# A change to a kernel

A Trainium2 kernel in Tile for eight cores. Each change is traced through the code before it is run; then its result is given, and at the end why.

## The inputs

From the reference program:

~~~python
kernel_name = 'mk_sandwich_d1_jaxref_r4_9dda8c'
~~~

The reference program's inputs, by name, type and shape, before any split over the cores:

~~~text
L0_attn_x: bfloat16 [1, 4096, 256]
L0_attn_ln1_g: bfloat16 [256]
L0_attn_ln1_b: bfloat16 [256]
L0_attn_ln2_g: bfloat16 [256]
L0_attn_ln2_b: bfloat16 [256]
L0_attn_att_mix_k: bfloat16 [1, 1, 256]
L0_attn_att_mix_v: bfloat16 [1, 1, 256]
L0_attn_att_mix_r: bfloat16 [1, 1, 256]
L0_attn_time_decay: bfloat16 [256]
L0_attn_time_first: bfloat16 [256]
L0_attn_Wk: bfloat16 [256, 256]
L0_attn_Wv: bfloat16 [256, 256]
L0_attn_Wr: bfloat16 [256, 256]
L0_attn_Wo: bfloat16 [256, 256]
L0_attn_ffn_mix_k: bfloat16 [1, 1, 256]
L0_attn_ffn_mix_r: bfloat16 [1, 1, 256]
L0_attn_Wk_ffn: bfloat16 [1024, 256]
L0_attn_Wr_ffn: bfloat16 [256, 256]
L0_attn_Wv_ffn: bfloat16 [256, 1024]
L0_ffn_w1s: bfloat16 [256, 1024]
L0_ffn_w2s: bfloat16 [256, 1024]
L0_ffn_w3s: bfloat16 [1024, 256]
L0_ffn_W1: bfloat16 [8, 256, 1024]
L0_ffn_W2: bfloat16 [8, 256, 1024]
L0_ffn_W3: bfloat16 [8, 1024, 256]
L0_ffn_Wg: bfloat16 [256, 8]
~~~

## The kernel

This version passes the check below. Parts that the changes do not touch are left out, as marked.

~~~python
import numpy as np
import ml_dtypes
import concourse.bass as bass
import concourse.tile as tile
from concourse import mybir
from concourse.libnrt import PhysicalAddress, get_dma_mask_from_physical, logical_to_physical_core_id
F32 = mybir.dt.float32
BF16 = mybir.dt.bfloat16
FP16 = mybir.dt.float16
AF = mybir.ActivationFunctionType
OP = mybir.AluOpType
AX = mybir.AxisListType
NCORES = 8
T = 512
C = 256
FF = 1024
NE = 8
CAP = 96
SL = NE * CAP
ST = CAP + 1
BIG = 1.0e30
def input_shard_spec():
    return {}
def _tables():
    tab = np.zeros((NCORES, 24), np.float32)
# ... lines 26 to 30 left out
        tab[c, 16] = m
        tab[c, 17] = (m - 1.0) * BIG
    cf = np.zeros((128, 513 + 32 + 32 + 8 + 32), np.float32)
    cf[:, 0:513] = np.arange(513, dtype=np.float32)[None]
    cf[:, 513:545] = np.tile(np.arange(8, dtype=np.float32) * ST, 4)[None]
    cf[:, 545:577] = np.tile(8.0 - np.arange(8, dtype=np.float32), 4)[None]
    cf[:, 577:585] = np.arange(128, dtype=np.float32)[:, None] + np.arange(8, dtype=np.float32)[None] * ST
    cf[:, 585:593] = np.arange(8, dtype=np.float32)[None] * ST + CAP
    idf = np.eye(128, dtype=np.float32)
    cb = np.zeros((128, 386), np.float32)
    cb[:, 0:128] = np.eye(128)
# ... lines 42 to 49 left out
def kernel(tc, ins, outs):
    nc = tc.nc
    ET = mybir.EngineType
    FB_ENG = (ET.Activation, ET.PE, ET.DVE, ET.SP, ET.Pool)
    SKIP = "a count of 512 tokens"
    nc.scalar.preload_act_table_set("natural_log_exp_and_others")
    I = {k.replace("L0_", "").replace("attn_", ""): v[tuple(slice(None) for _ in v.shape)] for k, v in ins.items()}
# ... lines 57 to 59 left out
    V, S, G, PE = nc.vector, nc.scalar, nc.gpsimd, nc.tensor
    SYNC = mybir.DependencyInfo(mybir.DependencyClass.Sync, mybir.DependencyReason.DATA)
    NOSYNC = mybir.DependencyInfo(mybir.DependencyClass.NoSync, mybir.DependencyReason.DATA)
# ... lines 63 to 70 left out
    with ExitStack() as es:
# ... lines 72 to 75 left out
        p1 = es1.enter_context(tc.sbuf_pool(name="p1", bufs=1))
        esA = ExitStack()
        raww = esA.enter_context(tc.sbuf_pool(name="raww", bufs=1))
        def t(shape, dt=F32, name=None, pool=cst, **k):
            return pool.tile(shape, dt, name=name, **k)
        xb = t([128, 4, C], BF16, "xb")
        nc.sync.dma_start(out=xb[:], in_=xin[bass.ds(pid * T, T), :].rearrange("(i p) c -> p i c", p=128))
        prA = t([5, C], BF16, "prA")
# ... lines 84 to 86 left out
        raw = {}
# ... lines 88 to 95 left out
        idb, trib, oneb, anti = cb[:, 0:128], cb[:, 128:256], cb[:, 256:384], cb[0:2, 384:386]
        tab = t([128, 24], F32, "tab")
# ... lines 98 to 102 left out
        cf = t([128, 617], F32, "cf")
        nc.sync.dma_start(out=cf[:], in_=d_cf[:])
        for n in ["Wo", "Wr_ffn"]:
            raw[n] = t([128, 2, C], BF16, "raw" + n, raww)
            nc.sync.dma_start(out=raw[n][:], in_=I[n].rearrange("(h p) c -> p h c", p=128))
        raw["Wk_ffn"] = t([128, 8, C], BF16, "rawWkf", raww)
        nc.sync.dma_start(out=raw["Wk_ffn"][:], in_=I["Wk_ffn"].rearrange("(h p) c -> p h c", p=128))
        raw["Wv_ffn"] = t([128, 2, FF], BF16, "rawWvf", raww)
        nc.sync.dma_start(out=raw["Wv_ffn"][:], in_=I["Wv_ffn"].rearrange("(h p) c -> p h c", p=128))
        wg = t([128, 2, NE], BF16, "wg")
        nc.sync.dma_start(out=wg[:], in_=I["ffn_Wg"].rearrange("(h p) e -> p h e", p=128))
        ch = t([128, SL + 256], FP16, "ch")
        nc.sync.dma_start(out=ch[:], in_=d_ch[:])
        iotaj = cf[:, 0:513]
        ectab, wt8, slotid, ovid = cf[:, 513:545], cf[:, 545:577], cf[:, 577:585], cf[:, 585:593]
# ... lines 118 to 120 left out
        w1, w2, w3 = [], [], []
        def loadw(e, pool, after=None):
            a = t([128, 2, FF], BF16, f"w1_{e}", pool)
            b = t([128, 2, FF], BF16, f"w2_{e}", pool)
            c = t([128, 8, C], BF16, f"w3_{e}", pool)
            s1 = I["ffn_w1s"] if e == 0 else I["ffn_W1"][e - 1]
            s2 = I["ffn_w2s"] if e == 0 else I["ffn_W2"][e - 1]
            s3 = I["ffn_w3s"] if e == 0 else I["ffn_W3"][e - 1]
            for d in (nc.sync.dma_start(out=a[:], in_=s1.rearrange("(h p) f -> p h f", p=128)),
                      nc.sync.dma_start(out=b[:], in_=s2.rearrange("(h p) f -> p h f", p=128)),
                      nc.sync.dma_start(out=c[:], in_=s3.rearrange("(h p) c -> p h c", p=128))):
                if after is not None:
                    tc.add_manual_dep(d.ins, after.ins.name, SYNC, reason="the exchange goes first")
            w1.append(a); w2.append(b); w3.append(c)
        for e in range(2):
            loadw(e, wts)
        neghalf = t([128, 8], F32, "neghalf")
        V.memset(neghalf[:], -0.5)
        epsc = t([128, 4], F32, "epsc")
        V.memset(epsc[:, 0:1], 1e-5)
        V.memset(epsc[:, 1:2], 1e-10)
        V.memset(epsc[:, 2:3], 43.0)
        x0 = t([128, 4, C], F32, "x0", p1)
        x0h = t([1, C], F32, "x0h", p1)
        x1 = t([128, 4, C], F32, "x1", p1)
        x1h = t([1, C], F32, "x1h", p1)
        with es1:
            ps1 = es1.enter_context(tc.psum_pool(name="ps1", bufs=1))
            wk = esA.enter_context(tc.sbuf_pool(name="wk", bufs=1))
            tmp = esA.enter_context(tc.sbuf_pool(name="tmp", bufs=2))
            MK, MV, GN1, BN1, MR, TD, TF, GN2, BN2, FK, FR = range(11)
            prm = t([128, 2, 16], F32, "prm")
            omx = t([128, 2, 16], F32, "omx")
            def P(n, h):
                return prm[:, h, n:n + 1]
            def params(src, n0, n):
                p = ps1.tile([128, 512], BF16, name="pp_ps", tag="tr", bufs=3)
                for h in range(2):
                    PE.transpose(p[:, h * 16:h * 16 + n], src[:, h * 128:(h + 1) * 128], idb[0:n, 0:n])
                V.tensor_copy(prm[:, :, n0:n0 + n], p[:, 0:32].rearrange("p (h n) -> p h n", h=2)[:, :, 0:n])
                V.tensor_scalar(omx[:, :, n0:n0 + n], prm[:, :, n0:n0 + n], -1.0, 1.0, OP.mult, OP.add)
            st = t([128, 5, 6], F32, "st", wk)
            mv = t([128, 5, 2], F32, "mv", wk)
            V.memset(mv[:], 1.0)
            for i in range(4):
# ... lines 166 to 175 left out
            V.scalar_tensor_tensor(nb1[:], mv[:, 0:4, 0], -1.0, rs1[:, 0:4], OP.mult, OP.mult)
            S.activation(lnv[:, 4:5], mv[:, 4, 1:2], AF.Ln, bias=epsc[:, 1:2], scale=1.0 + 1e-5)
            S.activation(rs1[:, 4:5], lnv[:, 4:5], AF.Exp, scale=-0.5)
            xn = t([128, 4, C], BF16, "xn", wk)
            xnh = t([2, C], BF16, "xnh", wk)
            for i in (0, 1, 2):
                V.tensor_scalar(xn[:, i, :], xb[:, i, :], mv[:, i, 0:1], rs1[:, i:i + 1], OP.subtract, OP.mult)
            S.activation(xn[:, 3, :], xb[:, 3, :], AF.Identity, bias=nb1[:, 3:4], scale=rs1[:, 3:4])
            V.tensor_scalar(xnh[:], xh[:], mv[0:2, 4, 0:1], rs1[0:2, 4:5], OP.subtract, OP.mult)
            params(prA, 0, 5)
            xnT = t([128, 2, 514], BF16, "xnT", wk)
            tails = ps1.tile([128, 16], F32, name="tails", tag="tail")
            for h in range(2):
                p = ps1.tile([128, 512], BF16, name="xnTp", tag="tr", bufs=3)
# ... lines 190 to 195 left out
                else:
                    V.tensor_scalar(xnT[:, h, 2:514], p[:], P(GN1, h), P(BN1, h), OP.mult, OP.add)
            for h in range(2):
                V.tensor_scalar(xnT[:, h, 0:2], tails[:, 8 + 2 * h:10 + 2 * h], P(GN1, h), P(BN1, h), OP.mult, OP.add)
            V.tensor_scalar(xnT[:, :, 0:2], xnT[:, :, 0:2], tab[:, 16:17], None, OP.mult)
            WA, WB = {}, {}
            def transw(n, mixn):
                p = ps1.tile([128, 2, C], BF16, name="wtp", tag="tr", bufs=3)
                for cc in range(2):
                    for dd in range(2):
                        PE.transpose(p[:, cc, dd * 128:(dd + 1) * 128], raw[n][:, dd, cc * 128:(cc + 1) * 128], idb)
                if mixn is None:
                    w = t([128, 2, C], BF16, "T" + n, p1)
                    V.tensor_copy(w[:], p[:])
                    return w, None
                a = t([128, 2, C], BF16, "A" + n, p1)
                b = t([128, 2, C], BF16, "B" + n, p1)
                for cc in range(2):
                    S.activation(a[:, cc, :], p[:, cc, :], AF.Copy, scale=prm[:, cc, mixn:mixn + 1])
                    V.tensor_scalar(b[:, cc, :], p[:, cc, :], omx[:, cc, mixn:mixn + 1], None, OP.mult)
                return a, b
            for n, m in [("Wk", MK), ("Wv", MV)]:
                WA[n], WB[n] = transw(n, m)
            params(prB, TD, 6)
            ewp = t([128, 2], F32, "ewp")
            wdec = t([128, 2], F32, "wdec")
# ... lines 222 to 228 left out
            def proj(n, h, tcol):
                p = ps1.tile([128, 512], F32, name="pj", tag="pj", bufs=4)
                ds_ = slice(h * 128, (h + 1) * 128)
                k = 0
                for W, off in ((WA[n], 2), (WB[n], 1)):
                    for cc in range(2):
                        PE.matmul(p[:], lhsT=W[:, cc, ds_], rhs=xnT[:, cc, off:off + 512], start=k == 0, stop=k == 3)
                        k += 1
                k = 0
                for W, off in ((WA[n], 1), (WB[n], 0)):
                    for cc in range(2):
                        PE.matmul(tails[:, tcol:tcol + 1], lhsT=W[:, cc, ds_], rhs=xnT[:, cc, off:off + 1], start=k == 0, stop=k == 3, skip_group_check=True)
                        k += 1
                return p
# ... lines 243 to 246 left out
            for h in range(2):
                p = proj("Wv", h, 2 + h)
                S.copy(vS[:, h, 1:513], p[:])
                V.tensor_copy(vS[:, h, 0:1], tails[:, 2 + h:3 + h])
            ppS = t([128, 2, 513], F32, "ppS", wk)
            aaS = t([128, 2, 513], BF16, "aaS", wk)
            bbS = t([128, 2, 513], BF16, "bbS", wk)
            V.memset(ppS[:, :, 0:1], -BIG)
            V.memset(aaS[:, :, 0:1], 0.0)
            V.memset(bbS[:, :, 0:1], 0.0)
            st6 = t([128, 6], F32, "st6", wk)
            d0s = []
            for h in range(2):
# ... lines 260 to 271 left out
            for h in range(2):
                d0, m1, m2, ek, ekv = d0s[h]
                V.tensor_tensor(ekv[:, 0:512], ek[:, 0:512], vS[:, h, 0:512], OP.mult)
                V.tensor_tensor_scan(bbS[:, h, 1:513], m2[:, 0:512], ek[:, 0:512], 0.0, OP.mult, OP.add)
                V.tensor_tensor_scan(aaS[:, h, 1:513], m2[:, 0:512], ekv[:, 0:512], 0.0, OP.mult, OP.add)
                G.tensor_copy(st6[:, h * 3 + 2:h * 3 + 3], ppS[:, h, 512:513])
                G.tensor_copy(st6[:, h * 3 + 1:h * 3 + 2], bbS[:, h, 512:513])
                V.tensor_copy(st6[:, h * 3:h * 3 + 1], aaS[:, h, 512:513])
            stp = ps1.tile([6, 128], F32, name="stp", tag="tail")
            PE.transpose(stp[:], st6[:], idf[:])
            V.tensor_copy(mine[:], stp[:])
            with tc.collective(replica_groups=groups, shared_outs=[every[:]], sems=1) as cc:
                (recv,) = cc.sems
                inc = cc.remote_dma_broadcast_einops(every[:], mine[:], remote_sem=recv, repeat="R p f -> S p R f")
                cc.wait_inc(recv, inc, acquire=[every[:]])
            WA["Wr"], WB["Wr"] = transw("Wr", MR)
            wj = t([128, 2, 513], F32, "wj", wk)
            wco = t([128, 2, 8], F32, "wco", wk)
            for h in range(2):
                G.tensor_scalar(wj[:, h, :], iotaj, wdec[:, h:h + 1], None, OP.mult)
                V.scalar_tensor_tensor(wco[:, h, :], tab[:, 0:8], wdec[:, h:h + 1], tab[:, 8:16], OP.mult, OP.add)
            for i in range(4):
# ... lines 294 to 298 left out
            for h in range(2):
                G.tensor_tensor(wj[:, h, :], ppS[:, h, :], wj[:, h, :], OP.subtract)
                p = proj("Wr", h, 4 + h)
                S.activation(rS[:, h, 1:513], p[:], AF.Relu, bias=epsc[:, 2:3])
                S.activation(rS[:, h, 0:1], tails[:, 4 + h:5 + h], AF.Relu, bias=epsc[:, 2:3])
            yl, qs, sr = [], [], []
            for h in range(2):
                d0, m3, ld, ed, num = d0s[h]
# ... lines 307 to 315 left out
                q = d0
                G.tensor_tensor(q[:], wj[:, h, :], ld[:], OP.add)
                s_ = t([128, 513], BF16, "sr", tmp)
                S.activation(rS[:, h, :], rS[:, h, :], AF.Exp, scale=-1.0, bias=epsc[:, 2:3])
                S.activation(rS[:, h, :], rS[:, h, :], AF.Ln, bias=1.0)
                S.activation(s_[:], rS[:, h, :], AF.Exp, scale=-1.0)
                y_ = t([128, 513], BF16, "yl", tmp)
                V.tensor_tensor(y_[:], num[:], rd[:], OP.mult)
                yl.append(y_); qs.append(q); sr.append(s_)
            WoT, _ = transw("Wo", None)
            WA["Wr_ffn"], WB["Wr_ffn"] = transw("Wr_ffn", FR)
            WkfT = t([128, 2, FF], BF16, "WkfT", p1)
            WvfT = t([128, 8, C], BF16, "WvfT", p1)
            for cc_ in range(2):
                p = ps1.tile([128, FF], BF16, name="wtp2", tag="tr", bufs=3)
                for f in range(8):
                    PE.transpose(p[:, f * 128:(f + 1) * 128], raw["Wk_ffn"][:, f, cc_ * 128:(cc_ + 1) * 128], idb)
                S.copy(WkfT[:, cc_, :], p[:])
            for g in range(2):
                p = ps1.tile([128, 4, C], BF16, name="wtp3", tag="tr", bufs=3)
                for f in range(4):
                    for dd in range(2):
                        PE.transpose(p[:, f, dd * 128:(dd + 1) * 128], raw["Wv_ffn"][:, dd, (g * 4 + f) * 128:(g * 4 + f + 1) * 128], idb)
                V.tensor_copy(WvfT[:, g * 4:(g + 1) * 4, :], p[:])
            gb = t([128, 2, 6], F32, "gb")
            for k, m in enumerate((prm, omx)):
                G.tensor_tensor(gb[:, :, 2 * k], m[:, :, FK], prm[:, :, GN2], OP.mult)
                G.tensor_tensor(gb[:, :, 2 * k + 1], m[:, :, FK], prm[:, :, BN2], OP.mult)
            wgs = ps1.tile([128, NE], F32, name="wgs", tag="tail")
            for h in range(2):
                PE.matmul(wgs[:], lhsT=oneb, rhs=wg[:, h, :], start=h == 0, stop=h == 1)
# ... lines 347 to 349 left out
            evT = ps1.tile([128, 8, 6], F32, name="evT", tag="tail")
            for r in range(8):
                PE.transpose(evT[:, r, :], every[:, r, :], idf[0:6, 0:6])
            ev4 = evT[:].rearrange("p r (h s) -> p s h r", h=2)
            Et = t([128, 2, 8], F32, "Et", wk)
            got = V.tensor_tensor(Et[:], ev4[:, 2], wco[:], OP.add)
            for e in range(2, 7):
                loadw(e, wts, got)
# ... lines 358 to 363 left out
            GAB = t([128, 2, 2, 8], F32, "GAB", wk)
# ... lines 365 to 391 left out
            ln2v = t([128, 5], F32, "ln2v", wk)
            xn2 = t([128, 4, C], BF16, "xn2", wk)
            xn2h = t([1, C], BF16, "xn2h", wk)
            pl_after = []
            for i in (-1, 0, 1, 2, 3):
                n = 1 if i < 0 else 128
                p = ps1.tile([n, C], F32, name="ao", tag="pj", bufs=4)
                js = slice(0, 1) if i < 0 else slice(1 + i * 128, 1 + (i + 1) * 128)
                for d in range(2):
                    PE.matmul(p[:], lhsT=rw[:, d, js], rhs=WoT[:, d, :], start=d == 0, stop=d == 1)
# ... lines 402 to 407 left out
                S.activation(ln2v[0:n, k:k + 1], mv2[0:n, k, 1:2], AF.Ln, bias=epsc[0:n, 0:1])
                pl_after.append(S.activation(rs2[0:n, k:k + 1], ln2v[0:n, k:k + 1], AF.Exp, scale=-0.5))
                if i >= 0:
                    V.scalar_tensor_tensor(nb2[:, k:k + 1], mv2[:, k, 0:1], -1.0, rs2[:, k:k + 1], OP.mult, OP.mult)
                    S.activation(xn2[:, i, :], x1[:, i, :], AF.Identity, bias=nb2[:, k:k + 1], scale=rs2[:, k:k + 1])
                else:
                    V.tensor_scalar(xn2h[:], x1h[:], mv2[0:1, 4, 0:1], rs2[0:1, 4:5], OP.subtract, OP.mult)
            pl = S.preload_act_table_set("gelu_and_others")
            for x_ in pl_after:
                tc.add_manual_dep(pl.ins, x_.ins.name, NOSYNC, reason="table order")
            x2T = t([128, 2, 513], BF16, "x2T", wk)
            xA = t([128, 2, 512], BF16, "xA", wk)
            xB = t([128, 2, 513], BF16, "xB", wk)
            xk2 = t([128, 2, 512], BF16, "xk2", wk)
            pts = []
            for h in range(2):
                p = ps1.tile([128, 514], BF16, name="x2p", tag="tr", bufs=3)
                hs = slice(h * 128, (h + 1) * 128)
                PE.transpose(p[:, 0:1], xn2h[:, hs], idb[0:1, 0:1])
                for i in range(4):
                    PE.transpose(p[:, 2 + i * 128:2 + (i + 1) * 128], xn2[:, i, hs], idb)
                pts.append(p)
            for h in range(2):
                p = pts[h]
                V.tensor_scalar(xB[:, h, 1:513], p[:, 2:514], gb[:, h, 2:3], gb[:, h, 3:4], OP.mult, OP.add)
                V.tensor_scalar(xB[:, h, 0:1], p[:, 0:1], gb[:, h, 2:3], gb[:, h, 3:4], OP.mult, OP.add)
                V.tensor_scalar(xB[:, h, 0:1], xB[:, h, 0:1], tab[:, 16:17], None, OP.mult)
                S.activation(xA[:, h, :], p[:, 2:514], AF.Identity, bias=gb[:, h, 1:2], scale=gb[:, h, 0:1])
                V.tensor_tensor(xk2[:, h, :], xA[:, h, :], xB[:, h, 0:512], OP.add)
            for h in range(2):
                p = pts[h]
                if h == 0:
                    S.activation(x2T[:, h, 1:513], p[:, 2:514], AF.Identity, bias=P(BN2, h), scale=P(GN2, h))
                else:
                    V.tensor_scalar(x2T[:, h, 1:513], p[:, 2:514], P(GN2, h), P(BN2, h), OP.mult, OP.add)
                V.tensor_scalar(x2T[:, h, 0:1], p[:, 0:1], P(GN2, h), P(BN2, h), OP.mult, OP.add)
                V.tensor_scalar(x2T[:, h, 0:1], x2T[:, h, 0:1], tab[:, 16:17], None, OP.mult)
            kfT = t([128, 8, 512], BF16, "kfT", wk)
            for f in range(8):
                p = ps1.tile([128, 512], F32, name="kf", tag="pj", bufs=4)
                for cc_ in range(2):
                    PE.matmul(p[:], lhsT=WkfT[:, cc_, f * 128:(f + 1) * 128], rhs=xk2[:, cc_, :], start=cc_ == 0, stop=cc_ == 1)
                rl = t([128, 512], BF16, "rl", tmp)
# ... lines 451 to 453 left out
            for i in range(4):
                p = ps1.tile([128, C], F32, name="rr", tag="tr", bufs=3)
# ... lines 456 to 468 left out
            X = t([128, 4, C], F32, "X", act)
            hi = t([128, 4, C], BF16, "hi", act)
            hiT = t([128, 2, 512], BF16, "hiT", act)
            XT = t([128, 2, 512], F32, "XT", wk)
            lg = ps1.tile([128, 4, NE], F32, name="lg", tag="tail")
            def norm(src, k):
                V.bn_stats(st3[:, k, :], src)
                V.bn_aggr(mv3[:, k, :], st3[:, k, :])
                V.tensor_scalar(rs3[:, k:k + 1], mv3[:, k, 1:2], 1e-5, None, OP.add)
                G.tensor_tensor(rs3[:, k:k + 1], rs3[:, k:k + 1], neghalf[:, 0:1], OP.pow)
                V.scalar_tensor_tensor(nb3[:, k:k + 1], mv3[:, k, 0:1], -1.0, rs3[:, k:k + 1], OP.mult, OP.mult)
            for i in range(4):
                p2 = ps1.tile([128, C], F32, name="kvp", tag="pj", bufs=4)
                for f in range(8):
                    PE.matmul(p2[:], lhsT=kfT[:, f, i * 128:(i + 1) * 128], rhs=WvfT[:, f, :], start=f == 0, stop=f == 7)
                th = ths[i]
                V.scalar_tensor_tensor(th[:], th[:], 1.0, p2[:], OP.add, OP.mult)
                V.scalar_tensor_tensor(x2[:, i, :], th[:], 0.5, x1[:, i, :], OP.mult, OP.add)
                norm(x2[:, i, :], i)
                S.activation(x2[:, i, :], x2[:, i, :], AF.Identity, bias=nb3[:, i:i + 1], scale=rs3[:, i:i + 1])
                V.tensor_tensor(X[:, i, :], x2[:, i, :], xb[:, i, :], OP.add)
                px = ps1.tile([128, 2, 128], F32, name="xtp", tag="pj", bufs=4)
                for h in range(2):
                    PE.transpose(px[:, h, :], X[:, i, h * 128:(h + 1) * 128], idf[:])
                S.copy(XT[:, :, i * 128:(i + 1) * 128], px[:])
                for h in range(2):
                    PE.matmul(lg[:, i, :], lhsT=XT[:, h, i * 128:(i + 1) * 128], rhs=wgc[:, h, :], start=h == 0, stop=h == 1, skip_group_check=True)
                norm(X[:, i, :], 4 + i)
                S.activation(hi[:, i, :], X[:, i, :], AF.Identity, bias=nb3[:, 4 + i:5 + i], scale=rs3[:, 4 + i:5 + i])
                ph = ps1.tile([128, 2, 128], BF16, name="hlp", tag="tr", bufs=3)
# ... lines 499 to 509 left out
            cum = ps1.tile([128, 5, NE], F32, name="cum", tag="tail")
# ... lines 511 to 521 left out
        with ExitStack() as es2:
            ps2 = es2.enter_context(tc.psum_pool(name="ps2", bufs=1))
            mo = es2.enter_context(tc.sbuf_pool(name="mo", bufs=1, reuse_waits="tile"))
            for e in range(7, 9):
                loadw(e, mo)
            mt = es2.enter_context(tc.sbuf_pool(name="mt", bufs=3))
            yps = [ps2.tile([128, 2, C], F32, name=f"y{i}") for i in range(2)]
            def yt(i):
                return yps[i // 2][:, i % 2, :]
            hs_ = t([128, 8, 512], BF16, "hsh", mo)
            for f in range(8):
                p1 = ps2.tile([128, 512], F32, name="h1", tag="h", bufs=4)
                p2 = ps2.tile([128, 512], F32, name="h2", tag="h", bufs=4)
# ... lines 535 to 540 left out
            def dense_overflow(ev):
                for dst, key, pat in ((w1[0], "ffn_W1", "e (h p) f -> p e h f"), (w2[0], "ffn_W2", "e (h p) f -> p e h f"), (w3[0], "ffn_W3", "e (h p) c -> p e h c")):
                    nc.sync.dma_start(out=dst[:], in_=I[key].rearrange(pat, p=128)[:, bass.ds(ev, 1), :, :].squeeze(1))
                omk = t([128, 512], BF16, "omk", mt)
                V.tensor_scalar(omk[:], srow[:], ovid[:, bass.ds(ev, 1)], None, OP.is_equal)
                for f in range(8):
                    p1 = ps2.tile([128, 512], F32, name="o1", tag="h", bufs=4)
                    p2 = ps2.tile([128, 512], F32, name="o2", tag="h", bufs=4)
                    for p, w in ((p1, w1[0]), (p2, w2[0])):
                        for h in range(2):
                            PE.matmul(p[:], lhsT=w[:, h, f * 128:(f + 1) * 128], rhs=hiT[:, h, :], start=h == 0, stop=h == 1)
                    g1 = t([128, 512], BF16, "g1", mt)
                    S.activation(g1[:], p1[:], AF.Gelu)
                    V.tensor_tensor(g1[:], g1[:], omk[:], OP.mult)
                    V.tensor_tensor(hs_[:, f, :], g1[:], p2[:], OP.mult)
                for i in range(4):
                    for f in range(8):
                        PE.matmul(yt(i), lhsT=hs_[:, f, i * 128:(i + 1) * 128], rhs=w3[0][:, f, :], start=False, stop=False, skip_group_check=True)
# ... lines 559 to 564 left out
            srp = ps2.tile([128, 512], F32, name="srp", tag="ms")
            PE.matmul(srp[:], lhsT=oneh, rhs=dg[:].rearrange("p i f -> p (i f)"), start=True, stop=True)
            srow = t([128, 512], FP16, "srow", mo)
            S.copy(srow[:], srp[:])
            PT = t([128, NE, 512], BF16, "PT", mo)
            for e in range(NE):
                V.tensor_scalar(PT[0:CAP, e, :], srow[0:CAP, :], slotid[0:CAP, e:e + 1], None, OP.is_equal)
            xg = t([128, 2, SL], BF16, "xg", mo)
            HSL = SL // 2
            for h in range(2):
                for z in range(2):
                    p = ps2.tile([128, HSL], F32, name="gp", tag="h", bufs=4)
# ... lines 577 to 582 left out
            for i in range(4):
                for f in range(8):
                    PE.matmul(yt(i), lhsT=hs_[:, f, i * 128:(i + 1) * 128], rhs=w3[0][:, f, :], start=f == 0 and i % 2 == 0, stop=False, skip_group_check=True)
            ye = t([128, NE, C], BF16, "ye", mo)
            for e in range(NE):
                es_ = slice(e * CAP, (e + 1) * CAP)
                he = t([128, 8, CAP], BF16, "he", mt)
                for g in range(2):
                    p1 = ps2.tile([128, 4, CAP], F32, name="e1", tag="h", bufs=4)
                    p2 = ps2.tile([128, 4, CAP], F32, name="e2", tag="h", bufs=4)
                    for p, w in ((p1, w1[e + 1]), (p2, w2[e + 1])):
                        for f in range(4):
                            for h in range(2):
                                ff = (g * 4 + f) * 128
                                PE.matmul(p[:, f, :], lhsT=w[:, h, ff:ff + 128], rhs=xg[:, h, es_], start=h == 0, stop=h == 1)
                    g1 = t([128, 4, CAP], BF16, "g1e", mt)
                    S.activation(g1[:], p1[:], AF.Gelu)
                    V.tensor_tensor(he[:, g * 4:(g + 1) * 4, :], g1[:], p2[:], OP.mult)
                p = ps2.tile([CAP, C], F32, name="yep", tag="ms")
                for f in range(8):
                    PE.matmul(p[:], lhsT=he[:, f, :], rhs=w3[e + 1][:, f, :], start=f == 0, stop=f == 7)
                V.tensor_copy(ye[0:CAP, e, :], p[:])
            cnt = nc.values_load(cmi[0:1, 0:1], min_val=0, max_val=T, engines=FB_ENG, skip_runtime_bounds_check_because=SKIP)
            with tc.If(cnt > CAP):
                with tc.For_i(0, NE) as ev:
                    dense_overflow(ev)
            for i in range(4):
                for e in range(NE):
                    PE.matmul(yt(i), lhsT=PT[0:CAP, e, i * 128:(i + 1) * 128], rhs=ye[0:CAP, e, :], start=False, stop=e == NE - 1, skip_group_check=True)
            allf = [t([128, 8, C], BF16, f"allf{i}", mo) for i in range(4)]
            st5 = t([128, 4, 6], F32, "st5", mo)
            mv5 = t([128, 4, 2], F32, "mv5", mo)
            rs5 = t([128, 4], F32, "rs5", mo)
            fin = t([128, 4, C], BF16, "fin", mo)
            orr = out.rearrange("(r i p) c -> p r i c", r=8, p=128)
            for i in range(4):
                V.bn_stats(st5[:, i, :], yt(i))
                V.bn_aggr(mv5[:, i, :], st5[:, i, :])
                V.tensor_scalar(rs5[:, i:i + 1], mv5[:, i, 1:2], 1e-5, None, OP.add)
                G.tensor_tensor(rs5[:, i:i + 1], rs5[:, i:i + 1], neghalf[:, 0:1], OP.pow)
                nb = t([128, 1], F32, "nb", mt)
                V.scalar_tensor_tensor(nb[:], mv5[:, i, 0:1], -1.0, rs5[:, i:i + 1], OP.mult, OP.mult)
                tt = t([128, C], F32, "tt", mt)
                S.activation(tt[:], yt(i), AF.Identity, bias=nb[:], scale=rs5[:, i:i + 1])
                V.tensor_tensor(fin[:, i, :], tt[:], X[:, i, :], OP.add)
            with tc.collective(replica_groups=groups, shared_outs=[a_[:] for a_ in allf], sems=4) as cc:
                for i in range(4):
                    for arm in tc.SwitchCoreId([ET.Pool], n=256):
# ... lines 631 to 635 left out
                        if rank == 0:
                            cc.wait_inc(cc.sems[i], sum(get_dma_mask_from_physical(p_, phys[0]).bit_count() for p_ in phys), acquire=[allf[i][:]])
                    with tc.If(pid == 0):
                        nc.sync.dma_start(out=orr[:, :, i, :], in_=allf[i][:])
~~~

## The check

Each version is built for the chip and then run in the instruction-level simulator with its race detector on. The run must end, and the outputs must be finite and agree with the reference within bounds. A version can fail by a data race, a semaphore race, a deadlock, NaN or inf, wrong values, a read of memory that it has not written, or a refusal by the build. The simulator fills memory that was never written with NaN and refuses most reads of bytes that still belong to an earlier tile. Tile gives a tile its slot at its first write; tiles of one tag take their slots in the order in which the code first writes them, while other ready work may be reordered; a deadlock over slots is found when the kernel is built. The race detector takes semaphore waits and drains, with what follows from them, as order. Queue order serves between TensorE's matmuls and transposes, except in the row-tile case below; on another engine it does not order a compute instruction's write after an earlier compute instruction's read, whatever the distance. It also counts as data races, when nothing orders them, two engines on one PSUM bank and 32-partition quadrant, reads included; two matmuls from different row tiles of one tiling mode into one bank and quadrant; and two Pool instructions in which different Q7 cores both read or both write the same 16 partitions, the cores being counted from each operand's start partition. A wait on an engine's compute instruction covers its earlier compute instructions. Most reads of SBUF or PSUM bytes last written under another tensor's name are refused, padding included.

## Change 1, to the kernel above

~~~diff
--- before.py
+++ after.py
@@ -35,6 +35,7 @@
     cf[:, 513:545] = np.tile(np.arange(8, dtype=np.float32) * ST, 4)[None]
     cf[:, 545:577] = np.tile(8.0 - np.arange(8, dtype=np.float32), 4)[None]
     cf[:, 577:585] = np.arange(128, dtype=np.float32)[:, None] + np.arange(8, dtype=np.float32)[None] * ST
+    cf[CAP:, 577:585] = -1.0
     cf[:, 585:593] = np.arange(8, dtype=np.float32)[None] * ST + CAP
     idf = np.eye(128, dtype=np.float32)
     cb = np.zeros((128, 386), np.float32)
@@ -134,8 +135,6 @@
             w1.append(a); w2.append(b); w3.append(c)
         for e in range(2):
             loadw(e, wts)
-        neghalf = t([128, 8], F32, "neghalf")
-        V.memset(neghalf[:], -0.5)
         epsc = t([128, 4], F32, "epsc")
         V.memset(epsc[:, 0:1], 1e-5)
         V.memset(epsc[:, 1:2], 1e-10)
@@ -148,6 +147,15 @@
             ps1 = es1.enter_context(tc.psum_pool(name="ps1", bufs=1))
             wk = esA.enter_context(tc.sbuf_pool(name="wk", bufs=1))
             tmp = esA.enter_context(tc.sbuf_pool(name="tmp", bufs=2))
+            warm = t([128, 512], BF16, "warm", wk)
+            V.memset(warm[:], 0.0)
+            wps = ps1.tile([128, 512], F32, name="wps", tag="pj", bufs=4)
+            def keep_warm(n, after=None):
+                for _ in range(n):
+                    m = PE.matmul(wps[:], lhsT=warm[:, 0:128], rhs=warm[:], start=True, stop=True, skip_group_check=True)
+                    if after is not None:
+                        tc.add_manual_dep(m.ins, after.ins.name, SYNC, reason="keeps the PE clock up")
+            keep_warm(16)
             MK, MV, GN1, BN1, MR, TD, TF, GN2, BN2, FK, FR = range(11)
             prm = t([128, 2, 16], F32, "prm")
             omx = t([128, 2, 16], F32, "omx")
@@ -159,6 +167,26 @@
                     PE.transpose(p[:, h * 16:h * 16 + n], src[:, h * 128:(h + 1) * 128], idb[0:n, 0:n])
                 V.tensor_copy(prm[:, :, n0:n0 + n], p[:, 0:32].rearrange("p (h n) -> p h n", h=2)[:, :, 0:n])
                 V.tensor_scalar(omx[:, :, n0:n0 + n], prm[:, :, n0:n0 + n], -1.0, 1.0, OP.mult, OP.add)
+            WA, WB = {}, {}
+            def transw(n, eng=None):
+                p = ps1.tile([128, 2, C], BF16, name="wtp", tag="tr", bufs=3)
+                for cc in range(2):
+                    for dd in range(2):
+                        PE.transpose(p[:, cc, dd * 128:(dd + 1) * 128], raw[n][:, dd, cc * 128:(cc + 1) * 128], idb)
+                w = t([128, 2, C], BF16, "T" + n, p1)
+                if eng is V:
+                    V.tensor_copy(w[:], p[:])
+                else:
+                    S.copy(w[:], p[:])
+                return w
+            def mixw(w, n, mixn):
+                a = t([128, 2, C], BF16, "A" + n, p1)
+                b = t([128, 2, C], BF16, "B" + n, p1)
+                for cc in range(2):
+                    V.tensor_scalar(a[:, cc, :], w[:, cc, :], prm[:, cc, mixn:mixn + 1], None, OP.mult)
+                    V.tensor_scalar(b[:, cc, :], w[:, cc, :], omx[:, cc, mixn:mixn + 1], None, OP.mult)
+                return a, b
+            TW = {n: transw(n) for n in ("Wk", "Wv")}
             st = t([128, 5, 6], F32, "st", wk)
             mv = t([128, 5, 2], F32, "mv", wk)
             V.memset(mv[:], 1.0)
@@ -176,13 +204,13 @@
             V.scalar_tensor_tensor(nb1[:], mv[:, 0:4, 0], -1.0, rs1[:, 0:4], OP.mult, OP.mult)
             S.activation(lnv[:, 4:5], mv[:, 4, 1:2], AF.Ln, bias=epsc[:, 1:2], scale=1.0 + 1e-5)
             S.activation(rs1[:, 4:5], lnv[:, 4:5], AF.Exp, scale=-0.5)
+            params(prA, 0, 5)
             xn = t([128, 4, C], BF16, "xn", wk)
             xnh = t([2, C], BF16, "xnh", wk)
             for i in (0, 1, 2):
                 V.tensor_scalar(xn[:, i, :], xb[:, i, :], mv[:, i, 0:1], rs1[:, i:i + 1], OP.subtract, OP.mult)
             S.activation(xn[:, 3, :], xb[:, 3, :], AF.Identity, bias=nb1[:, 3:4], scale=rs1[:, 3:4])
             V.tensor_scalar(xnh[:], xh[:], mv[0:2, 4, 0:1], rs1[0:2, 4:5], OP.subtract, OP.mult)
-            params(prA, 0, 5)
             xnT = t([128, 2, 514], BF16, "xnT", wk)
             tails = ps1.tile([128, 16], F32, name="tails", tag="tail")
             for h in range(2):
@@ -198,24 +226,8 @@
             for h in range(2):
                 V.tensor_scalar(xnT[:, h, 0:2], tails[:, 8 + 2 * h:10 + 2 * h], P(GN1, h), P(BN1, h), OP.mult, OP.add)
             V.tensor_scalar(xnT[:, :, 0:2], xnT[:, :, 0:2], tab[:, 16:17], None, OP.mult)
-            WA, WB = {}, {}
-            def transw(n, mixn):
-                p = ps1.tile([128, 2, C], BF16, name="wtp", tag="tr", bufs=3)
-                for cc in range(2):
-                    for dd in range(2):
-                        PE.transpose(p[:, cc, dd * 128:(dd + 1) * 128], raw[n][:, dd, cc * 128:(cc + 1) * 128], idb)
-                if mixn is None:
-                    w = t([128, 2, C], BF16, "T" + n, p1)
-                    V.tensor_copy(w[:], p[:])
-                    return w, None
-                a = t([128, 2, C], BF16, "A" + n, p1)
-                b = t([128, 2, C], BF16, "B" + n, p1)
-                for cc in range(2):
-                    S.activation(a[:, cc, :], p[:, cc, :], AF.Copy, scale=prm[:, cc, mixn:mixn + 1])
-                    V.tensor_scalar(b[:, cc, :], p[:, cc, :], omx[:, cc, mixn:mixn + 1], None, OP.mult)
-                return a, b
             for n, m in [("Wk", MK), ("Wv", MV)]:
-                WA[n], WB[n] = transw(n, m)
+                WA[n], WB[n] = mixw(TW[n], n, m)
             params(prB, TD, 6)
             ewp = t([128, 2], F32, "ewp")
             wdec = t([128, 2], F32, "wdec")
@@ -249,11 +261,10 @@
                 S.copy(vS[:, h, 1:513], p[:])
                 V.tensor_copy(vS[:, h, 0:1], tails[:, 2 + h:3 + h])
             ppS = t([128, 2, 513], F32, "ppS", wk)
-            aaS = t([128, 2, 513], BF16, "aaS", wk)
-            bbS = t([128, 2, 513], BF16, "bbS", wk)
+            abS = t([128, 2, 2, 513], BF16, "abS", wk)
+            aaS, bbS = abS[:, 0], abS[:, 1]
             V.memset(ppS[:, :, 0:1], -BIG)
-            V.memset(aaS[:, :, 0:1], 0.0)
-            V.memset(bbS[:, :, 0:1], 0.0)
+            V.memset(abS[:, :, :, 0:1], 0.0)
             st6 = t([128, 6], F32, "st6", wk)
             d0s = []
             for h in range(2):
@@ -274,9 +285,9 @@
                 V.tensor_tensor(ekv[:, 0:512], ek[:, 0:512], vS[:, h, 0:512], OP.mult)
                 V.tensor_tensor_scan(bbS[:, h, 1:513], m2[:, 0:512], ek[:, 0:512], 0.0, OP.mult, OP.add)
                 V.tensor_tensor_scan(aaS[:, h, 1:513], m2[:, 0:512], ekv[:, 0:512], 0.0, OP.mult, OP.add)
-                G.tensor_copy(st6[:, h * 3 + 2:h * 3 + 3], ppS[:, h, 512:513])
-                G.tensor_copy(st6[:, h * 3 + 1:h * 3 + 2], bbS[:, h, 512:513])
-                V.tensor_copy(st6[:, h * 3:h * 3 + 1], aaS[:, h, 512:513])
+                if h == 0:
+                    V.tensor_copy(st6[:, 4:6], ppS[:, :, 512])
+            V.tensor_copy(st6[:, 0:4].rearrange("p (s h) -> p s h", s=2), abS[:, :, :, 512])
             stp = ps1.tile([6, 128], F32, name="stp", tag="tail")
             PE.transpose(stp[:], st6[:], idf[:])
             V.tensor_copy(mine[:], stp[:])
@@ -284,7 +295,7 @@
                 (recv,) = cc.sems
                 inc = cc.remote_dma_broadcast_einops(every[:], mine[:], remote_sem=recv, repeat="R p f -> S p R f")
                 cc.wait_inc(recv, inc, acquire=[every[:]])
-            WA["Wr"], WB["Wr"] = transw("Wr", MR)
+            WA["Wr"], WB["Wr"] = mixw(transw("Wr", V), "Wr", MR)
             wj = t([128, 2, 513], F32, "wj", wk)
             wco = t([128, 2, 8], F32, "wco", wk)
             for h in range(2):
@@ -299,8 +310,8 @@
             for h in range(2):
                 G.tensor_tensor(wj[:, h, :], ppS[:, h, :], wj[:, h, :], OP.subtract)
                 p = proj("Wr", h, 4 + h)
-                S.activation(rS[:, h, 1:513], p[:], AF.Relu, bias=epsc[:, 2:3])
-                S.activation(rS[:, h, 0:1], tails[:, 4 + h:5 + h], AF.Relu, bias=epsc[:, 2:3])
+                V.tensor_scalar(rS[:, h, 1:513], p[:], -43.0, None, OP.max)
+                V.tensor_scalar(rS[:, h, 0:1], tails[:, 4 + h:5 + h], -43.0, None, OP.max)
             yl, qs, sr = [], [], []
             for h in range(2):
                 d0, m3, ld, ed, num = d0s[h]
@@ -316,31 +327,28 @@
                 q = d0
                 G.tensor_tensor(q[:], wj[:, h, :], ld[:], OP.add)
                 s_ = t([128, 513], BF16, "sr", tmp)
-                S.activation(rS[:, h, :], rS[:, h, :], AF.Exp, scale=-1.0, bias=epsc[:, 2:3])
+                S.activation(rS[:, h, :], rS[:, h, :], AF.Exp, scale=-1.0)
                 S.activation(rS[:, h, :], rS[:, h, :], AF.Ln, bias=1.0)
                 S.activation(s_[:], rS[:, h, :], AF.Exp, scale=-1.0)
                 y_ = t([128, 513], BF16, "yl", tmp)
                 V.tensor_tensor(y_[:], num[:], rd[:], OP.mult)
                 yl.append(y_); qs.append(q); sr.append(s_)
-            WoT, _ = transw("Wo", None)
-            WA["Wr_ffn"], WB["Wr_ffn"] = transw("Wr_ffn", FR)
+            WoT = transw("Wo", V)
+            WA["Wr_ffn"], WB["Wr_ffn"] = mixw(transw("Wr_ffn", V), "Wr_ffn", FR)
             WkfT = t([128, 2, FF], BF16, "WkfT", p1)
             WvfT = t([128, 8, C], BF16, "WvfT", p1)
             for cc_ in range(2):
-                p = ps1.tile([128, FF], BF16, name="wtp2", tag="tr", bufs=3)
-                for f in range(8):
-                    PE.transpose(p[:, f * 128:(f + 1) * 128], raw["Wk_ffn"][:, f, cc_ * 128:(cc_ + 1) * 128], idb)
-                S.copy(WkfT[:, cc_, :], p[:])
-            for g in range(2):
-                p = ps1.tile([128, 4, C], BF16, name="wtp3", tag="tr", bufs=3)
-                for f in range(4):
+                for g in range(2):
+                    p = ps1.tile([128, 512], BF16, name="wtp2", tag="tr", bufs=3)
+                    for f in range(4):
+                        PE.transpose(p[:, f * 128:(f + 1) * 128], raw["Wk_ffn"][:, g * 4 + f, cc_ * 128:(cc_ + 1) * 128], idb)
+                    G.tensor_copy(WkfT[:, cc_, g * 512:(g + 1) * 512], p[:])
+            for g in range(4):
+                p = ps1.tile([128, 2, C], BF16, name="wtp3", tag="tr", bufs=3)
+                for f in range(2):
                     for dd in range(2):
-                        PE.transpose(p[:, f, dd * 128:(dd + 1) * 128], raw["Wv_ffn"][:, dd, (g * 4 + f) * 128:(g * 4 + f + 1) * 128], idb)
-                V.tensor_copy(WvfT[:, g * 4:(g + 1) * 4, :], p[:])
-            gb = t([128, 2, 6], F32, "gb")
-            for k, m in enumerate((prm, omx)):
-                G.tensor_tensor(gb[:, :, 2 * k], m[:, :, FK], prm[:, :, GN2], OP.mult)
-                G.tensor_tensor(gb[:, :, 2 * k + 1], m[:, :, FK], prm[:, :, BN2], OP.mult)
+                        PE.transpose(p[:, f, dd * 128:(dd + 1) * 128], raw["Wv_ffn"][:, dd, (g * 2 + f) * 128:(g * 2 + f + 1) * 128], idb)
+                G.tensor_copy(WvfT[:, g * 2:(g + 1) * 2, :], p[:])
             wgs = ps1.tile([128, NE], F32, name="wgs", tag="tail")
             for h in range(2):
                 PE.matmul(wgs[:], lhsT=oneb, rhs=wg[:, h, :], start=h == 0, stop=h == 1)
@@ -350,7 +358,7 @@
             evT = ps1.tile([128, 8, 6], F32, name="evT", tag="tail")
             for r in range(8):
                 PE.transpose(evT[:, r, :], every[:, r, :], idf[0:6, 0:6])
-            ev4 = evT[:].rearrange("p r (h s) -> p s h r", h=2)
+            ev4 = evT[:].rearrange("p r (s h) -> p s h r", h=2)
             Et = t([128, 2, 8], F32, "Et", wk)
             got = V.tensor_tensor(Et[:], ev4[:, 2], wco[:], OP.add)
             for e in range(2, 7):
@@ -393,7 +401,7 @@
             xn2 = t([128, 4, C], BF16, "xn2", wk)
             xn2h = t([1, C], BF16, "xn2h", wk)
             pl_after = []
-            for i in (-1, 0, 1, 2, 3):
+            for i in (0, 1, -1, 2, 3):
                 n = 1 if i < 0 else 128
                 p = ps1.tile([n, C], F32, name="ao", tag="pj", bufs=4)
                 js = slice(0, 1) if i < 0 else slice(1 + i * 128, 1 + (i + 1) * 128)
@@ -409,39 +417,32 @@
                 pl_after.append(S.activation(rs2[0:n, k:k + 1], ln2v[0:n, k:k + 1], AF.Exp, scale=-0.5))
                 if i >= 0:
                     V.scalar_tensor_tensor(nb2[:, k:k + 1], mv2[:, k, 0:1], -1.0, rs2[:, k:k + 1], OP.mult, OP.mult)
-                    S.activation(xn2[:, i, :], x1[:, i, :], AF.Identity, bias=nb2[:, k:k + 1], scale=rs2[:, k:k + 1])
+                    pl_after.append(S.activation(xn2[:, i, :], x1[:, i, :], AF.Identity, bias=nb2[:, k:k + 1], scale=rs2[:, k:k + 1]))
                 else:
                     V.tensor_scalar(xn2h[:], x1h[:], mv2[0:1, 4, 0:1], rs2[0:1, 4:5], OP.subtract, OP.mult)
             pl = S.preload_act_table_set("gelu_and_others")
             for x_ in pl_after:
                 tc.add_manual_dep(pl.ins, x_.ins.name, NOSYNC, reason="table order")
             x2T = t([128, 2, 513], BF16, "x2T", wk)
-            xA = t([128, 2, 512], BF16, "xA", wk)
-            xB = t([128, 2, 513], BF16, "xB", wk)
+            xB = t([128, 2, 512], BF16, "xB", wk)
             xk2 = t([128, 2, 512], BF16, "xk2", wk)
-            pts = []
             for h in range(2):
                 p = ps1.tile([128, 514], BF16, name="x2p", tag="tr", bufs=3)
                 hs = slice(h * 128, (h + 1) * 128)
                 PE.transpose(p[:, 0:1], xn2h[:, hs], idb[0:1, 0:1])
                 for i in range(4):
                     PE.transpose(p[:, 2 + i * 128:2 + (i + 1) * 128], xn2[:, i, hs], idb)
-                pts.append(p)
-            for h in range(2):
-                p = pts[h]
-                V.tensor_scalar(xB[:, h, 1:513], p[:, 2:514], gb[:, h, 2:3], gb[:, h, 3:4], OP.mult, OP.add)
-                V.tensor_scalar(xB[:, h, 0:1], p[:, 0:1], gb[:, h, 2:3], gb[:, h, 3:4], OP.mult, OP.add)
-                V.tensor_scalar(xB[:, h, 0:1], xB[:, h, 0:1], tab[:, 16:17], None, OP.mult)
-                S.activation(xA[:, h, :], p[:, 2:514], AF.Identity, bias=gb[:, h, 1:2], scale=gb[:, h, 0:1])
-                V.tensor_tensor(xk2[:, h, :], xA[:, h, :], xB[:, h, 0:512], OP.add)
-            for h in range(2):
-                p = pts[h]
                 if h == 0:
                     S.activation(x2T[:, h, 1:513], p[:, 2:514], AF.Identity, bias=P(BN2, h), scale=P(GN2, h))
+                    S.activation(x2T[:, h, 0:1], p[:, 0:1], AF.Identity, bias=P(BN2, h), scale=P(GN2, h))
                 else:
                     V.tensor_scalar(x2T[:, h, 1:513], p[:, 2:514], P(GN2, h), P(BN2, h), OP.mult, OP.add)
-                V.tensor_scalar(x2T[:, h, 0:1], p[:, 0:1], P(GN2, h), P(BN2, h), OP.mult, OP.add)
+                    V.tensor_scalar(x2T[:, h, 0:1], p[:, 0:1], P(GN2, h), P(BN2, h), OP.mult, OP.add)
                 V.tensor_scalar(x2T[:, h, 0:1], x2T[:, h, 0:1], tab[:, 16:17], None, OP.mult)
+            for h in range(2):
+                V.tensor_scalar(xB[:, h, :], x2T[:, h, 0:512], omx[:, h, FK:FK + 1], None, OP.mult)
+                V.tensor_scalar(xk2[:, h, :], x2T[:, h, 1:513], prm[:, h, FK:FK + 1], None, OP.mult)
+                V.tensor_tensor(xk2[:, h, :], xk2[:, h, :], xB[:, h, :], OP.add)
             kfT = t([128, 8, 512], BF16, "kfT", wk)
             for f in range(8):
                 p = ps1.tile([128, 512], F32, name="kf", tag="pj", bufs=4)
@@ -474,20 +475,22 @@
             def norm(src, k):
                 V.bn_stats(st3[:, k, :], src)
                 V.bn_aggr(mv3[:, k, :], st3[:, k, :])
-                V.tensor_scalar(rs3[:, k:k + 1], mv3[:, k, 1:2], 1e-5, None, OP.add)
-                G.tensor_tensor(rs3[:, k:k + 1], rs3[:, k:k + 1], neghalf[:, 0:1], OP.pow)
-                V.scalar_tensor_tensor(nb3[:, k:k + 1], mv3[:, k, 0:1], -1.0, rs3[:, k:k + 1], OP.mult, OP.mult)
+                G.tensor_scalar(rs3[:, k:k + 1], mv3[:, k, 1:2], 1e-5, -0.5, OP.add, OP.pow)
+                G.scalar_tensor_tensor(nb3[:, k:k + 1], mv3[:, k, 0:1], -1.0, rs3[:, k:k + 1], OP.mult, OP.mult)
+            kvps = []
             for i in range(4):
                 p2 = ps1.tile([128, C], F32, name="kvp", tag="pj", bufs=4)
                 for f in range(8):
                     PE.matmul(p2[:], lhsT=kfT[:, f, i * 128:(i + 1) * 128], rhs=WvfT[:, f, :], start=f == 0, stop=f == 7)
-                th = ths[i]
+                kvps.append(p2)
+            for i in range(4):
+                p2, th = kvps[i], ths[i]
                 V.scalar_tensor_tensor(th[:], th[:], 1.0, p2[:], OP.add, OP.mult)
                 V.scalar_tensor_tensor(x2[:, i, :], th[:], 0.5, x1[:, i, :], OP.mult, OP.add)
                 norm(x2[:, i, :], i)
                 S.activation(x2[:, i, :], x2[:, i, :], AF.Identity, bias=nb3[:, i:i + 1], scale=rs3[:, i:i + 1])
                 V.tensor_tensor(X[:, i, :], x2[:, i, :], xb[:, i, :], OP.add)
-                px = ps1.tile([128, 2, 128], F32, name="xtp", tag="pj", bufs=4)
+                px = ps1.tile([128, 2, 128], F32, name="xtp", tag="tr", bufs=3)
                 for h in range(2):
                     PE.transpose(px[:, h, :], X[:, i, h * 128:(h + 1) * 128], idf[:])
                 S.copy(XT[:, :, i * 128:(i + 1) * 128], px[:])
@@ -568,7 +571,7 @@
             S.copy(srow[:], srp[:])
             PT = t([128, NE, 512], BF16, "PT", mo)
             for e in range(NE):
-                V.tensor_scalar(PT[0:CAP, e, :], srow[0:CAP, :], slotid[0:CAP, e:e + 1], None, OP.is_equal)
+                V.tensor_scalar(PT[:, e, :], srow[:], slotid[:, e:e + 1], None, OP.is_equal)
             xg = t([128, 2, SL], BF16, "xg", mo)
             HSL = SL // 2
             for h in range(2):
@@ -586,7 +589,9 @@
             ye = t([128, NE, C], BF16, "ye", mo)
             for e in range(NE):
                 es_ = slice(e * CAP, (e + 1) * CAP)
-                he = t([128, 8, CAP], BF16, "he", mt)
+                he_ = t([128, 8 * CAP + 128 - CAP], BF16, "he", mt)
+                he = he_[:, 0:8 * CAP].rearrange("p (f s) -> p f s", f=8)
+                G.memset(he_[:, 8 * CAP:], 0.0)
                 for g in range(2):
                     p1 = ps2.tile([128, 4, CAP], F32, name="e1", tag="h", bufs=4)
                     p2 = ps2.tile([128, 4, CAP], F32, name="e2", tag="h", bufs=4)
@@ -598,28 +603,30 @@
                     g1 = t([128, 4, CAP], BF16, "g1e", mt)
                     S.activation(g1[:], p1[:], AF.Gelu)
                     V.tensor_tensor(he[:, g * 4:(g + 1) * 4, :], g1[:], p2[:], OP.mult)
-                p = ps2.tile([CAP, C], F32, name="yep", tag="ms")
+                p = ps2.tile([128, C], F32, name="yep", tag="ms")
                 for f in range(8):
-                    PE.matmul(p[:], lhsT=he[:, f, :], rhs=w3[e + 1][:, f, :], start=f == 0, stop=f == 7)
-                V.tensor_copy(ye[0:CAP, e, :], p[:])
+                    PE.matmul(p[:], lhsT=he_[:, f * CAP:f * CAP + 128], rhs=w3[e + 1][:, f, :], start=f == 0, stop=f == 7)
+                V.tensor_copy(ye[:, e, :], p[:])
             cnt = nc.values_load(cmi[0:1, 0:1], min_val=0, max_val=T, engines=FB_ENG, skip_runtime_bounds_check_because=SKIP)
             with tc.If(cnt > CAP):
                 with tc.For_i(0, NE) as ev:
                     dense_overflow(ev)
             for i in range(4):
                 for e in range(NE):
-                    PE.matmul(yt(i), lhsT=PT[0:CAP, e, i * 128:(i + 1) * 128], rhs=ye[0:CAP, e, :], start=False, stop=e == NE - 1, skip_group_check=True)
+                    PE.matmul(yt(i), lhsT=PT[:, e, i * 128:(i + 1) * 128], rhs=ye[:, e, :], start=False, stop=e == NE - 1, skip_group_check=True)
             allf = [t([128, 8, C], BF16, f"allf{i}", mo) for i in range(4)]
             st5 = t([128, 4, 6], F32, "st5", mo)
             mv5 = t([128, 4, 2], F32, "mv5", mo)
             rs5 = t([128, 4], F32, "rs5", mo)
+            ln5 = t([128, 4], F32, "ln5", mo)
+            S.preload_act_table_set("natural_log_exp_and_others")
             fin = t([128, 4, C], BF16, "fin", mo)
             orr = out.rearrange("(r i p) c -> p r i c", r=8, p=128)
             for i in range(4):
                 V.bn_stats(st5[:, i, :], yt(i))
                 V.bn_aggr(mv5[:, i, :], st5[:, i, :])
-                V.tensor_scalar(rs5[:, i:i + 1], mv5[:, i, 1:2], 1e-5, None, OP.add)
-                G.tensor_tensor(rs5[:, i:i + 1], rs5[:, i:i + 1], neghalf[:, 0:1], OP.pow)
+                S.activation(ln5[:, i:i + 1], mv5[:, i, 1:2], AF.Ln, bias=epsc[:, 0:1])
+                S.activation(rs5[:, i:i + 1], ln5[:, i:i + 1], AF.Exp, scale=-0.5)
                 nb = t([128, 1], F32, "nb", mt)
                 V.scalar_tensor_tensor(nb[:], mv5[:, i, 0:1], -1.0, rs5[:, i:i + 1], OP.mult, OP.mult)
                 tt = t([128, C], F32, "tt", mt)
~~~

### Trace

1. The hunks in order.
 - `_tables`: `cf[CAP:, 577:585] = -1.0`, which is the `slotid` columns of rows 96 to 127.
 - `neghalf` and its memset are removed.
 - New `warm` (SBUF, `wk`) and `wps` (PSUM, tag "pj"), with 16 matmuls from `keep_warm(16)`.
 - `transw` is split into `transw` and `mixw`, with early `wtp` tiles in tag "tr"; `params(prA, 0, 5)` moves up.
 - `aaS` and `bbS` become views of `abS`; the `st6` column order changes, and so does the `ev4` rearrange.
 - The `Wr` clamp moves from ScalarE `Relu` to VectorE `OP.max`, and the Exp loses its bias.
 - `WkfT` and `WvfT` are built from smaller "tr" tiles, copied out by `G.tensor_copy`; `gb` is removed.
 - The `ao` loop order changes and `pl_after` gains entries; `xA` goes, and `xB`, `xk2` are computed from `x2T`.
 - `norm` uses two Pool instructions; the four `kvp` tiles are filled first; `xtp` moves to tag "tr".
 - `PT`, `he_`, `yep` and `ye` span 128 partitions.
 - The last norm uses Ln and Exp with a table preload.

2. The `slotid` padding. Does row 96 and up match anything? `V.tensor_scalar(PT[:, e, :], srow[:], slotid[:, e:e + 1], None, OP.is_equal)` gives zero there unless `srow` holds -1. The lines that build `dg` are left out. `srow` itself is written on all 128 partitions by `S.copy(srow[:], srp[:])`, so nothing unwritten is read. No fault shows on the printed lines.

3. `keep_warm`. `V.memset(warm[:], 0.0)` writes all 512 columns before the matmuls. `wps` is [128, 512] F32, 2,048 bytes, one bank. The 16 matmuls all have `start=True` and write one bank from one engine with full row tiles, so queue order serves. `wps` has no printed use after them, so its "pj" slot is released; the next "pj" tiles are those of `proj`. Legal.

4. `transw` and `mixw`. `TW` transposes `raw["Wk"]` and `raw["Wv"]`, loaded earlier in left-out lines, into two "tr" tiles of 128 × 512 BF16, 1,024 bytes each. Each is evacuated by `S.copy(w[:], p[:])`, a ScalarE read of PSUM, which is allowed. `mixw` reads `prm` column MK = 0 or MV = 1, which `params(prA, 0, 5)` wrote before. For FR = 10, `params(prB, TD, 6)` covers 5 to 10. Closed.

5. The state layout. Does the new column order agree with its reader? `V.tensor_copy(st6[:, 4:6], ppS[:, :, 512])` puts pp of h = 0, 1 in columns 4, 5. The second copy views columns 0 to 3 as (s, h): aa0, aa1, bb0, bb1. The reader `"p r (s h) -> p s h r"` with h = 2 puts index 2·s + h, so `ev4[:, 2]` is columns 4, 5, pp. They agree. All six columns are written before `PE.transpose(stp[:], st6[:], idf[:])`.

6. The clamp. Old: r = relu(x + 43), then exp(43 − r) = exp(−max(x, −43)). New: `OP.max` with -43.0, then `scale=-1.0`. The value is equal. VectorE reads one PSUM input, writes SBUF.

7. The weight transposes for the FFN. First trip, cc_ = 0, g = 0: `p = ps1.tile([128, 512], BF16, name="wtp2", tag="tr", bufs=3)`. `ps1` is `tc.psum_pool(name="ps1", bufs=1)`, so `p` lies in PSUM. PE transposes f = 0..3 into columns 0 to 511. Indices: `g * 4 + f` runs 0..3, then 4..7, and the destination `g * 512` covers 1,024 columns; the arithmetic is right. The copy out is `G.tensor_copy(WkfT[:, cc_, g * 512:(g + 1) * 512], p[:])`. Which engine is G? `V, S, G, PE = nc.vector, nc.scalar, nc.gpsimd, nc.tensor`, so it is GpSimd with a PSUM source. The Trainium skill (PSUM) states that GpSimd can neither read nor write PSUM, and that a GpSimd operation with a PSUM operand fails the verifier. The engine is named explicitly, not `nc.any`, so no rerouting chooses another engine.

8. Does the second loop repeat it? `G.tensor_copy(WvfT[:, g * 2:(g + 1) * 2, :], p[:])` reads `wtp3`, again a `ps1` tile. For g = 0..3 that is four further such instructions, so eight in all. They are under no condition and occur on every build. This is a refusal.

9. Other Pool instructions. In `norm`, `mv3`, `rs3` and `nb3` are allocated in left-out lines; the passing code already had Pool reading and writing `rs3`, which places it in SBUF. `G.memset(he_[:, 8 * CAP:], 0.0)` writes columns 768 to 799 of an SBUF tile.

10. The rest. The last `he_` slice, f = 7, is 672 to 800, the tile's full 800 columns; earlier slices overlap the next f, written by VectorE. Rows 96 and up of `ye` are finite and meet zeros of `PT`. The four `kvp` tiles fill the four "pj" slots, and `xtp` has left that tag, so `xtp` needs no slot held by a `kvp` tile. `ln5` and `rs5` are written before their reads. Printed uses of `gb` and `neghalf` are all replaced; left-out lines may hold others, not judged.

11. Weighing. The state layout, padding and clamp are consistent. The eight GpSimd copies out of PSUM are certain on every schedule and met before any simulation. The forecast is that the build will refuse the kernel at the `wtp2` copy.

Verdict before the run: the build refuses it (chance of passing: 2 in 100).

### Result

The version was refused by the build.

~~~text
ValueError: I-495 (InstTensorCopy): ins[0], tensor 'wtp2_490', is in PSUM, which the Pool engine (nc.gpsimd) cannot read or write, and the compiler refuses it. Issue this instruction on nc.vector or nc.scalar, or give it a tensor in SBUF
~~~

## Trying a fix

Step 7 found it: `wtp2_490` in the message is the `ps1` tile of the first `wtp2` trip, and I-495 is its `G.tensor_copy` into `WkfT`. Step 8's `wtp3` copy has the same slip. Both need an engine that reads PSUM.

~~~diff
--- before.py
+++ after.py
@@ -343,5 +343,5 @@
                     for f in range(4):
                         PE.transpose(p[:, f * 128:(f + 1) * 128], raw["Wk_ffn"][:, g * 4 + f, cc_ * 128:(cc_ + 1) * 128], idb)
-                    G.tensor_copy(WkfT[:, cc_, g * 512:(g + 1) * 512], p[:])
+                    S.copy(WkfT[:, cc_, g * 512:(g + 1) * 512], p[:])
             for g in range(4):
                 p = ps1.tile([128, 2, C], BF16, name="wtp3", tag="tr", bufs=3)
@@ -349,5 +349,5 @@
                     for dd in range(2):
                         PE.transpose(p[:, f, dd * 128:(dd + 1) * 128], raw["Wv_ffn"][:, dd, (g * 2 + f) * 128:(g * 2 + f + 1) * 128], idb)
-                G.tensor_copy(WvfT[:, g * 2:(g + 1) * 2, :], p[:])
+                V.tensor_copy(WvfT[:, g * 2:(g + 1) * 2, :], p[:])
             wgs = ps1.tile([128, NE], F32, name="wgs", tag="tail")
             for h in range(2):
~~~

ScalarE and VectorE may read PSUM, and the version before the change copied these two weights with them. The tiles, their tag "tr" and all eight copies stay, so no space or slot count changes. The remaining risk lies in what the refusal hid: the extra weight tiles in `p1`, the two-operation Pool instructions in `norm`, and any `srow` value of -1 against the padded `slotid`. None shows a fault on printed lines, so a pass is likely. Chance of passing: 80 in 100.

The patched version was refused by the build.

~~~text
AssertionError: tensor_scalar on nc.gpsimd: op0=add and op1=pow must each be one of bypass, add, subtract, mult, max, min, is_equal, is_gt, is_ge, is_le, is_lt, the Pool engine's TENSOR_SCALAR op set (neuron-cc: NCC_IXCG966 "Instruction engine check failed (Pool)"; a bit-vector op pair is a Vector-engine-only form there, NCC_IBIR766). not_equal and the bit-vector ops run on nc.vector.tensor_scalar; divide, pow, mod and abs_max on neither engine's tensor_scalar
~~~

### A second try, on top of the first

The first cause was right: the PSUM refusal is gone, and a second one that it hid now shows. In `norm`, `G.tensor_scalar(rs3[:, k:k + 1], mv3[:, k, 1:2], 1e-5, -0.5, OP.add, OP.pow)` is the printed Pool call with op0=add and op1=pow; the message's list for Pool has add and lacks pow, and it says that neither engine's `tensor_scalar` takes pow. The change set this off by folding two instructions into one and deleting `neghalf`. The repair must raise to -0.5 in a form that builds: `G.tensor_tensor` with `neghalf`, as in the passing kernel, after an add that can stay on Pool. No printed line of the passing kernel has `scalar_tensor_tensor` on Pool, so `nb3` is likely at risk too; a Pool product and a Pool multiply by -1.0 replace it.

~~~diff
--- before.py
+++ after.py
@@ -136,4 +136,6 @@
         for e in range(2):
             loadw(e, wts)
+        neghalf = t([128, 8], F32, "neghalf")
+        V.memset(neghalf[:], -0.5)
         epsc = t([128, 4], F32, "epsc")
         V.memset(epsc[:, 0:1], 1e-5)
@@ -476,6 +478,8 @@
                 V.bn_stats(st3[:, k, :], src)
                 V.bn_aggr(mv3[:, k, :], st3[:, k, :])
-                G.tensor_scalar(rs3[:, k:k + 1], mv3[:, k, 1:2], 1e-5, -0.5, OP.add, OP.pow)
-                G.scalar_tensor_tensor(nb3[:, k:k + 1], mv3[:, k, 0:1], -1.0, rs3[:, k:k + 1], OP.mult, OP.mult)
+                G.tensor_scalar(rs3[:, k:k + 1], mv3[:, k, 1:2], 1e-5, None, OP.add)
+                G.tensor_tensor(rs3[:, k:k + 1], rs3[:, k:k + 1], neghalf[:, 0:1], OP.pow)
+                G.tensor_tensor(nb3[:, k:k + 1], mv3[:, k, 0:1], rs3[:, k:k + 1], OP.mult)
+                G.tensor_scalar(nb3[:, k:k + 1], nb3[:, k:k + 1], -1.0, None, OP.mult)
             kvps = []
             for i in range(4):
~~~

Each `tensor_scalar` on Pool in `norm` now has only add or mult, both in the message's list, and pow returns in the `tensor_tensor` form that passed. The values are unchanged, since the factor -1.0 only flips a sign. `neghalf` adds 32 bytes per partition, which the passing kernel also held. All operands start at partition 0, so the Q7 cores keep their partitions. What the build refusals hid remains: SBUF space for the new weight tiles, slot order and the padded `slotid`. Chance of passing: 80 in 100.

The patched version passed the check.

The run confirms that the check accepts both repairs; the patched version was not run on a chip. It cures both faults and gives up the folded power and the removal of `neghalf`. The split of `nb3` into two Pool instructions rests on a guess that no run tested alone. The first try's "None shows a fault on printed lines" is false: the pow in `norm` stood on a printed line and was refused.

## Why change 1 failed

Two rules decide the case. The first comes from the first message, and the Trainium skill (PSUM) states the same: GpSimd can neither read nor write PSUM. Before the change `S.copy` and `V.tensor_copy` evacuated these tiles, and ScalarE and VectorE may both read PSUM. Naming the engine outright leaves nothing to pick another one.

The second rule comes from the second message: `tensor_scalar` on Pool takes a fixed set of operations, and neither engine's `tensor_scalar` takes pow. Before the change `norm` added 1e-5 with `V.tensor_scalar` and raised to -0.5 with `G.tensor_tensor` and `neghalf`, a form that builds. A build stops at its first refusal, so the first fault hid this one although both stand on printed lines.

On a chip. The build refuses this version, so no program exists and nothing reaches a chip.

The trace in hindsight. The forecast was right. Step 7 decided it, through the pool of `p` and the name `G`. Step 8 counts four more copies, eight in all: 2 × 2 for `wtp2` plus 4 for `wtp3`, which holds. The trace missed the second refusal: step 9 looked at where the operands of `norm` lie and did not ask whether Pool's `tensor_scalar` takes `OP.pow`, and step 10 let `neghalf` go as replaced. Step 9 did not ask whether `G.scalar_tensor_tensor` is legal on Pool either; the patched version drops that instruction, so no result judges it. Steps 2, 4, 9 and 10 leave points to left-out lines: `dg`, the loads of `raw`, the allocation of `rs3`, other uses of `gb`. The patched version passes with those parts as the change has them, so none of them fails this check. Step 10 also left open other uses of `neghalf`; the second try restores that tile, so no result judges its removal.

To carry over. When a change moves a copy or other compute to `nc.gpsimd`, trace each operand to its pool: an operand in PSUM means refusal, so the instruction must go to VectorE or ScalarE, or its operand must lie in SBUF. Then check each operation against what that instruction takes on that engine: pow passes in `G.tensor_tensor` and is refused in `G.tensor_scalar`.
